# A change to a kernel

A Trainium2 kernel in raw Bass. Each change is traced through the code before it is run; then its result is given, and at the end why.

## The inputs

From the reference program:

~~~python
kernel_name = 'mk_seq_postln_d2_jaxref_r8_0cbe8a'
~~~

The reference program's inputs, by name, type and shape:

~~~text
L0_attn_x: float32 [8, 256, 128]
L0_attn_key_w: float32 [128, 128]
L0_attn_key_b: float32 [128]
L0_attn_vq_w: float32 [256, 128]
L0_attn_out_w: float32 [128, 128]
L0_attn_out_b: float32 [128]
L0_ffn_W: float32 [8, 128, 128]
L0_ffn_b: float32 [8, 128]
L0_ffn_logits: float32 [8]
L0_ffn_u: float32 [8]
L1_attn_projection_1nck: float32 [1, 16, 128, 8]
L1_attn_halves: float32 [16, 28]
L1_attn_diagonals_nk: float32 [16, 8]
L1_attn_mixer_w: float32 [128, 128]
L1_attn_mixer_b: float32 [128]
L1_ffn_w1_w: float32 [512, 128]
L1_ffn_w1_s: float32 [512]
L1_ffn_w2_w: float32 [512, 128]
L1_ffn_w2_s: float32 [512]
L1_ffn_h1_w: float32 [512, 512]
L1_ffn_h1_s: float32 [512]
L1_ffn_h2_w: float32 [512, 512]
L1_ffn_h2_s: float32 [512]
L1_ffn_w3_w: float32 [128, 512]
L1_ffn_w3_s: float32 [128]
~~~

## The kernel

This version passes the check below. Parts that the changes do not touch are left out, as marked.

~~~python
from contextlib import ExitStack
import concourse.bass as bass
from concourse import mybir
F32 = mybir.dt.float32
F32R = mybir.dt.float32r
I32 = mybir.dt.int32
I16 = mybir.dt.int16
BF16 = mybir.dt.bfloat16
ALU = mybir.AluOpType
ACT = mybir.ActivationFunctionType
AX_X = mybir.AxisListType.X
P = 128
SEQS, SEQ = 8, 256
GS = 2
T = GS * SEQ
NT = T // P
NG = SEQS // GS
TPS = SEQ // P
HEADS, HD = 16, 8
OPS = 8
HID = 512
NH = HID // P
EPS = 1e-5
STATES = 4
READS = 4
WARM_UP = 8
CREDIT = 1
RP, B4, B5, LOW, LAST, HIGH0 = HD, 5, 4, 2 * NH - 1, NH + 1, NH
CB = (3 * NH // 2 + 1, 3 * NH // 2)
OB = (NH // 2, NH // 2)
HIGH = 2 * NH
EARLY_LOWS = 2
POOL_GELUS = ((1, range(NH - 1)), (2, range(NH - 2)))
PROJECTIONS = 3
def nth(group, per_group, k):
    return group * per_group + k
PACKS = (
    ("project", (("key_w", P), ("value_w", P), ("query_w", P), ("blocks", P), ("key_b", 1))),
    ("attend", (("rep", HD * P), ("out_b", P), ("out_w_rep", HD * P), ("out_w", P))),
    ("metric", (("ident", P), ("proj", P), ("proj_t", P), ("metric", P), ("mixer_w", P), ("mixer_b", P))),
    ("scales", (("rank", OPS), ("logits", OPS), ("noise", OPS), ("s1", NH), ("s2", NH), ("h1s", NH), ("h2s", NH),
                ("s3", 1))),
    ("mlp", (("w1", HID), ("w2", HID), ("w3", NH * P))),
    ("hidden1", (("h1", NH * HID),)),
    ("hidden2", (("h2", NH * HID),)),
)
def first(group):
    return isinstance(group, int) and group == 0
MLP_PACKS = ("mlp", "hidden1", "hidden2")
MLP_COLUMNS = {"mlp": 2 * HID + NH * P, "hidden1": NH * HID, "hidden2": NH * HID}
def build(nc, x_tok, x_chan, packs, out):
    with ExitStack() as ctx:
        def sb(name, shape, dt=F32):
            return ctx.enter_context(nc.sbuf_tensor(name, shape, dt))
        def bank(name):
            return ctx.enter_context(nc.psum_tensor(name, [P, T], F32))
        def sem(name):
            return ctx.enter_context(nc.semaphore(name))
        lent = {name: sb(name + "_lent", [P, 4 * T]) for name in ("normed", "xT")}
        pack_sb, view = {}, {}
        for pack, parts in PACKS:
# ... lines 62 to 64 left out
            for name, n in parts:
                view[name] = pack_sb[pack][:, at:at + n]
                at += n
        def cut(name, n):
            return view[name].rearrange("p (k c) -> p k c", k=n)
        key_w_sb, value_w_sb, query_w_sb, key_b_sb = view["key_w"], view["value_w"], view["query_w"], view["key_b"]
        rep_sb, blocks_sb, ident_sb = cut("rep", HD), view["blocks"], view["ident"]
        out_w_sb, out_w_rep_sb, out_b_sb = view["out_w"], cut("out_w_rep", HD), view["out_b"]
        rank_sb, logits_sb, noise_sb = view["rank"], view["logits"], view["noise"]
        proj_sb, proj_t_sb, metric_sb = view["proj"], view["proj_t"], view["metric"]
        mixer_w_sb, mixer_b_sb = view["mixer_w"], view["mixer_b"]
        rounded = {pack: sb(f"{pack}_rounded", [P, n], F32R) for pack, n in MLP_COLUMNS.items()}
        mlp_forms = (rounded["mlp"][:], pack_sb["mlp"])
# ... lines 78 to 84 left out
        rep_r = sb("rep_r", [P, HD, P], F32R)
# ... lines 86 to 91 left out
        xT, xt = lent["xT"], sb("xt", [P, T])
        res0 = sb("res0", [P, T])
        keep = sb("keep", [P, NG * T])
        query = sb("query", [P, NG * T])
        value = sb("value", [P, SEQS + GS, SEQ + 1])
        dvalue = sb("dvalue", [P, T])
        dvalue_parts = [sb(f"dvalue_{which}", [P, T], F32R) for which in ("high", "low")]
        state = sb("state", [P, STATES, T])
        read = sb("read", [P, READS, T])
        direct = sb("direct", [P, T])
        normed_lent = [lent["normed"][:, n * T:(n + 1) * T] for n in range(4)]
        xT_lent = [lent["xT"][:, n * T:(n + 1) * T] for n in range(4)]
        total = [sb("total0", [P, T])[:], normed_lent[0], normed_lent[1], xT_lent[2]]
# ... lines 105 to 111 left out
        x3T_parts = [sb(f"x3T_{which}", [P, T], F32R) for which in ("high", "low")]
        res1, res2, res3 = sb("res1", [P, T]), sb("res2", [P, T]), sb("res3", [P, T])
        heads, moved = xT_lent[0], xT_lent[1]
# ... lines 115 to 117 left out
        even, odd = ([sb(f"hid_{n}_{which}", [P, NH, T], F32R) for which in ("high", "low")] for n in ("even", "odd"))
# ... lines 119 to 123 left out
        rep_bank = [bank("rep_bank0"), bank("rep_bank1")]
        y1_bank = bank("y1_bank")
        b4_bank, b5_bank = bank("b4_bank"), bank("b5_bank")
        proj_bank = [bank("proj_bank"), b4_bank]
        c_bank = [bank("c6_bank"), bank("c7_bank")]
        loaded = {pack: sem(pack + "_loaded") for pack, _ in PACKS}
        xT_loaded = [sem(f"xT{g}_loaded") for g in range(NG)]
        xt_loaded, stored = sem("xt_loaded"), sem("stored")
        const_ready, route_step, top_ready, chosen_loaded, pm_ready, pm_copied = (
            sem("const_ready"), sem("route_step"), sem("top_ready"), sem("chosen_loaded"), sem("pm_ready"),
            sem("pm_copied"))
        proj_ready, proj_out = sem("proj_ready"), sem("proj_out")
        sum_ready, direct_ready, attended = sem("sum_ready"), sem("direct_ready"), sem("attended")
        dv_ready, rep_ready, scan_done, read_ready, y1_ready = (
            sem("dv_ready"), sem("rep_ready"), sem("scan_done"), sem("read_ready"), sem("y1_ready"))
# ... lines 139 to 149 left out
        dv_whole, dv_high = sem("dv_whole"), sem("dv_high")
        rep_cast = sem("rep_cast")
# ... lines 152 to 155 left out
        ln_moments = [sem(f"ln{n}_moments") for n in range(4)]
        ln_varied = [sem(f"ln{n}_varied") for n in range(4)]
        ln_rstd = [sem(f"ln{n}_rstd") for n in range(4)]
        ln_out = [sem(f"ln{n}_out") for n in range(4)]
        def tile(j):
            return slice(j * P, (j + 1) * P)
        def y1_sums(a, c):
            return a if c is None else a + c
        def gated_banks(m):
            return ((o_ready, o_free, rep_bank, OB), (c_ready, c_free, c_bank, CB))[m % 2]
        def steps(step, eng):
            step(0, None, None)
            step(1, 0, None)
            with eng.Fori(0, NG - 2) as c:
                step(c + 2, c + 1, c)
            step(None, NG - 1, NG - 2)
            step(None, None, NG - 1)
        block = ctx.enter_context(nc.Block())
        @block.sync
        def _(sp):
            def load_pack(pack):
                sp.dma_start(pack_sb[pack][:], packs[pack]).then_inc(loaded[pack], 16)
            def load_tokens(g):
                sp.dma_start(xt[:].rearrange("p (j c) -> p j c", j=NT),
                             x_tok[bass.ts(g, NT), :, :].rearrange("j p c -> p j c")).then_inc(xt_loaded, 16)
            load_pack("project")
            for g in range(NG):
                at = slice(g * T, (g + 1) * T)
                sp.dma_start(xT[:, at], x_chan[:, at]).then_inc(xT_loaded[g], 16)
                if g == 0:
                    load_pack("scales")
                    load_pack("attend")
            load_tokens(0)
            for pack in ("mlp", "hidden1", "hidden2", "metric"):
                load_pack(pack)
            sp.wait_ge(route_step, 13)
            at = bass.ds(nc.sync.value_load(expert[0:1, 0:1], min_val=0, max_val=OPS - 1), 1)
            for dst, src in ((chosen_w, packs["ffn_w"]), (chosen_b, packs["ffn_b"])):
                sp.dma_start(dst[:].unsqueeze(1), src[at, :, :].rearrange("o p c -> p o c")).then_inc(chosen_loaded, 16)
            with sp.Fori(1, NG) as g:
                sp.wait_ge(res_ready[0], g)
# ... lines 197 to 214 left out
            def residual(n, group, out_, in_, bias):
                view = "p (j c) -> p j c"
                nc.gpsimd.tensor_tensor(out_[:].rearrange(view, j=NT), in_[:].rearrange(view, j=NT),
                                        bias[:].unsqueeze(1).to_broadcast([P, NT, P]), ALU.add).then_inc(res_ready[n], 1)
            def inverse_std(n, group):
                pool.wait_ge(ln_varied[n], nth(group, 1, 1))
                nc.gpsimd.tensor_tensor(rstd[n][:], varied[n][:], power[:], ALU.pow).then_inc(ln_rstd[n], 1)
            def normalise_last(c):
                def tiles(x):
                    return x.rearrange("p (j c) -> p j c", j=NT)
                pool.wait_ge(stored, 16 * (c + CREDIT))
                nc.gpsimd.tensor_tensor(tiles(normed[3]), tiles(total[3]),
                                        moments[3][:, :, 0:1].to_broadcast([P, NT, P]), ALU.subtract).then_inc(centred, 1)
                pool.wait_ge(centred, nth(c, 1, 1))
                pool.wait_ge(ln_rstd[3], nth(c, 1, 1))
                nc.gpsimd.tensor_tensor(tiles(normed[3]), tiles(normed[3]),
                                        rstd[3][:].unsqueeze(2).to_broadcast([P, NT, P]), ALU.mult).then_inc(ln_out[3], NT)
            def low_part(layer, m):
                nc.gpsimd.tensor_tensor(hid_parts[layer][1][:, m, :], hid[:, m, :],
                                        hid_parts[layer][0][:, m, :].bitcast(F32), ALU.subtract).then_inc(low_ready, 1)
            def low_gelu(c, layer, m):
                pool.wait_ge(c_free[m % 2], nth(c, CB[m % 2], NH // 2 * layer + m // 2 + 1) + CREDIT)
                low_part(layer, m)
# ... lines 238 to 275 left out
        def _(act):
            def routing():
                act.wait_ge(route_step, 1)
                nc.scalar.activation(route[:, 1, :], route[:, 0, :], ACT.Exp, accum_out=route[:, 2, 0:1]).then_inc(route_step, 1)
                nc.scalar.activation(route[:, 3, :], noise_sb[:], ACT.Ln).then_inc(route_step, 1)
                act.wait_ge(route_step, 3)
                nc.scalar.activation(route[:, 4, 0:1], route[:, 2, 0:1], ACT.Ln).then_inc(route_step, 1)
                nc.scalar.activation(route[:, 5, :], route[:, 3, :], ACT.Ln, scale=-1.0).then_inc(route_step, 1)
            def projections(numbers):
                for n in numbers:
                    g, k = divmod(n, PROJECTIONS)
                    bank_ = proj_bank[n % 2]
                    act.wait_ge(proj_ready, n + 1)
                    if k == 0:
                        ins = nc.scalar.activation(keep[:, g * T:(g + 1) * T], bank_[:], ACT.Sigmoid, bias=key_b_sb)
                    elif k == 1:
                        ins = nc.scalar.copy(value[:, g * GS:(g + 1) * GS, 1:SEQ + 1],
                                             bank_[:].rearrange("p (s t) -> p s t", s=GS))
                    else:
                        ins = nc.scalar.copy(query[:, g * T:(g + 1) * T], bank_[:])
                    ins.then_inc(proj_out, 1)
                    if n == 1:
                        act.wait_ge(loaded["attend"], 16)
                        nc.scalar.copy(rep_r[:], rep_sb).then_inc(rep_cast, 1)
            def move(b, k, out_, bank_, free, n=T):
                act.wait_ge(b_ready, nth(b, B4 + B5, k))
                nc.scalar.copy(out_, bank_[:, 0:n]).then_inc(free, 1)
            def silu(c, m):
                ready, free, bank_, per = gated_banks(m)
                act.wait_ge(ready[0], nth(c, per[0], m // 2 + 1))
                nc.scalar.activation(gate[:, m, :], bank_[0][:], ACT.Silu, scale=s1_sb[:, m:m + 1]).then_inc(free[0], 1)
            def high_product(c, m):
                free, per = gated_banks(m)[1], gated_banks(m)[3]
                act.wait_ge(free[1], nth(c, per[1], m // 2 + 1) + CREDIT)
                nc.scalar.copy(hid_parts[0][0][:, m, :], hid[:, m, :]).then_inc(high0_ready, 1)
            def round_weights():
                for pack in MLP_PACKS:
                    act.wait_ge(loaded[pack], 16)
                    nc.scalar.copy(rounded[pack][:], pack_sb[pack]).then_inc(weights_ready, 1)
            def sum_low_halves(i):
                pack = MLP_PACKS[i]
                n = MLP_COLUMNS[pack]
                halves = pack_sb[pack].bitcast(I16).rearrange("p (n two) -> p n two", two=2)
                nc.scalar.activation(scratch[i][:, 0:n], halves[:, :, 0], ACT.Abs,
                                     accum_out=low_sums[:, i:i + 1]).then_inc(low_summed, 1)
            def gelu(c, layer, m):
                act.wait_ge(c_ready[m % 2], nth(c, CB[m % 2], NH // 2 * layer + m // 2 + 1))
                scale = (h1s_sb, h2s_sb)[layer - 1][:, m:m + 1]
                nc.scalar.activation(hid_parts[layer][0][:, m, :], c_bank[m % 2][:], ACT.Gelu,
                                     scale=scale).then_inc(gelu_high, 1)
                nc.scalar.activation(hid[:, m, :], c_bank[m % 2][:], ACT.Gelu, scale=scale).then_inc(c_free[m % 2], 1)
            def step(a, b, c):
                if first(a):
                    act.wait_ge(const_ready, 1)
                    nc.scalar.activation(spare[:], ones[:, 0:1], ACT.Sigmoid)
                    act.wait_ge(loaded["project"], 16)
                    act.wait_ge(const_ready, 3)
                    projections(range(0, PROJECTIONS))
                    act.wait_ge(loaded["scales"], 16)
                    routing()
                    round_weights()
                    for i in range(len(MLP_PACKS)):
                        sum_low_halves(i)
                    projections(range(PROJECTIONS, 2 * PROJECTIONS))
                if first(b):
                    act.wait_ge(pm_ready, 1)
                    nc.scalar.copy(proj_metric[:], proj_bank[0][:, 0:P]).then_inc(pm_copied, 1)
                    projections(range(2 * PROJECTIONS, 3 * PROJECTIONS))
                if c is not None:
                    gelu(c, 1, 0)
                    act.wait_ge(ln_out[2], nth(c, NT, NT))
                    nc.scalar.copy(res3[:], normed[2]).then_inc(res_ready[3], 1)
                    for m in range(1, NH):
                        gelu(c, 1, m)
# ... lines 350 to 353 left out
                if c is not None:
                    gelu(c, 2, 0)
                if b is not None:
                    move(b, 7, mixed[:].rearrange("p s c -> p (s c)"), b4_bank, b4_free, GS * P)
                if first(b):
                    projections(range(3 * PROJECTIONS, NG * PROJECTIONS - 1))
                if c is not None:
                    for m in range(1, NH):
                        gelu(c, 2, m)
                if b is not None:
                    move(b, 9, x3T_parts[0][:], b4_bank, x3_high)
                if b is not None and c is not None:
                    nc.scalar.activation(spare[:], ones[:, 0:1], ACT.Silu)
                if c is not None:
                    act.wait_ge(c_ready[0], nth(c, CB[0], CB[0]))
                    nc.scalar.activation(narrowed, c_bank[0][:], ACT.Copy, scale=s3_sb[:, 0:1]).then_inc(c_free[0], 1)
                if b is not None:
# ... lines 371 to 388 left out
        def _(dve):
            def shifted_logits():
                v = nc.vector
                dve.wait_ge(loaded["scales"], 16)
                v.reduce_max(route[:, 6, 0:1], logits_sb[:], AX_X).then_inc(top_ready, 1)
                dve.wait_ge(top_ready, 1)
                v.tensor_scalar(route[:, 0, :], logits_sb[:], route[:, 6, 0:1], None, ALU.subtract).then_inc(route_step, 1)
            def route_on(k):
                v = nc.vector
                dve.wait_ge(route_step, 5 + k)
                if k == 0:
                    ins = v.tensor_scalar(route[:, 7, :], route[:, 0, :], route[:, 4, 0:1], None, ALU.subtract)
                elif k == 1:
                    ins = v.tensor_tensor(route[:, 8, :], route[:, 7, :], route[:, 5, :], ALU.subtract)
                elif k == 2:
                    ins = v.reduce_max(route[:, 9, 0:1], route[:, 8, :], AX_X)
                elif k == 3:
                    ins = v.tensor_scalar(route[:, 10, :], route[:, 8, :], route[:, 9, 0:1], None, ALU.is_equal)
                elif k == 4:
                    ins = v.tensor_tensor(route[:, 11, :], route[:, 10, :], rank_sb[:], ALU.mult)
                elif k == 5:
                    ins = v.reduce_max(route[:, 12, 0:1], route[:, 11, :], AX_X)
                elif k == 6:
                    ins = v.tensor_scalar(route[:, 13, 0:1], route[:, 12, 0:1], 1.0, -1.0, ALU.max, ALU.mult)
                else:
                    ins = v.tensor_scalar(expert[:], route[:, 13, 0:1], float(OPS), None, ALU.add)
                ins.then_inc(route_step, 1)
            def rounding_flag():
                dve.wait_ge(flag_ready, 1)
                nc.vector.reduce_max(route[:, 15, 0:1], proj_bank[0][:, P:P + len(MLP_PACKS)], AX_X).then_inc(flag_ready, 1)
                dve.wait_ge(flag_ready, 2)
                nc.vector.tensor_scalar(fits_flag[:], route[:, 15, 0:1], 0.0, None, ALU.is_equal).then_inc(flag_ready, 1)
            def norm_sum(n, group, ready, value_, bank_, summed, sums):
                dve.wait_ge(ready, value_)
                dve.wait_ge(res_ready[n], nth(group, 1, 1))
                nc.vector.tensor_tensor(total[n][:], bank_[:], (res0, res1, res2, res3)[n][:],
                                        ALU.add).then_inc(summed, 1)
                dve.wait_ge(summed, sums)
            def norm_stats(n):
                for j in range(NT):
                    ins = nc.vector.bn_stats(stats[n][:, j, :], total[n][:, tile(j)])
                ins.then_inc(ln_stats[n], 1)
            def norm_aggregate(n, group):
                dve.wait_ge(const_ready, 3)
                dve.wait_ge(ln_stats[n], nth(group, 1, 1))
                for j in range(NT):
                    ins = nc.vector.bn_aggr(moments[n][:, j, :], stats[n][:, j, :])
                ins.then_inc(ln_moments[n], 1)
                dve.wait_ge(ln_moments[n], nth(group, 1, 1))
                nc.vector.tensor_scalar(varied[n][:], moments[n][:, :, 1], EPS, None, ALU.add).then_inc(ln_varied[n], 1)
            def norm_out(n, group):
                dve.wait_ge(ln_rstd[n], nth(group, 1, 1))
                if n == 2 and not first(group):
                    dve.wait_ge(res_ready[3], group)
                for j in range(NT):
                    nc.vector.tensor_scalar(normed[n][:, tile(j)], total[n][:, tile(j)], moments[n][:, j, 0:1],
                                            rstd[n][:, j:j + 1], ALU.subtract, ALU.mult).then_inc(ln_out[n], 1)
            def value_steps(a):
                seqs = bass.ts(a, GS)
                nc.vector.tensor_tensor(dvalue[:].rearrange("p (s t) -> p s t", s=GS), value[:, seqs, 0:SEQ],
                                        value[:, seqs, 1:SEQ + 1], ALU.subtract).then_inc(dv_whole, 1)
            def scan(a, e):
                dve.wait_ge(rep_ready, nth(a, RP, e + 1))
                if not first(a) or e >= STATES:
                    dve.wait_ge(read_ready, nth(a, RP, e + 1 - STATES))
                for s in range(GS):
                    at = slice(s * SEQ, (s + 1) * SEQ)
                    ins = nc.vector.tensor_tensor_scan(state[:, e % STATES, at], rep_bank[e % 2][:, at],
                                                       keep[:, bass.ds(a * T + s * SEQ, SEQ)], 0.0, ALU.add, ALU.mult)
                ins.then_inc(scan_done, 1)
            def read_state(a, e):
                dve.wait_ge(scan_done, nth(a, RP, e + 1))
                if not first(a) or e >= READS:
                    dve.wait_ge(attended, nth(a, RP, e + 1 - READS))
                nc.vector.tensor_tensor(read[:, e % READS, :], state[:, e % STATES, :], query[:, bass.ts(a, T)],
                                        ALU.mult).then_inc(read_ready, 1)
            def product(c, m):
                ready, free, bank_, per = gated_banks(m)
                dve.wait_ge(ready[1], nth(c, per[1], m // 2 + 1))
                dve.wait_ge(free[0], nth(c, per[0], m // 2 + 1) + CREDIT)
                nc.vector.scalar_tensor_tensor(hid[:, m, :], bank_[1][:], s2_sb[:, m:m + 1], gate[:, m, :],
                                               ALU.mult, ALU.mult).then_inc(free[1], 1)
            def low_last_gelu(c, layer, m):
                dve.wait_ge(c_free[m % 2], nth(c, CB[m % 2], NH // 2 * layer + m // 2 + 1) + CREDIT)
                nc.vector.tensor_tensor(hid_parts[layer][1][:, m, :], hid[:, m, :],
                                        hid_parts[layer][0][:, m, :].bitcast(F32), ALU.subtract).then_inc(low_last, 1)
            def low_x3T(b):
                dve.wait_ge(x3_high, nth(b, 1, 1))
                nc.vector.tensor_tensor(x3T_parts[1][:], b4_bank[:], x3T_parts[0][:].bitcast(F32),
                                        ALU.subtract).then_inc(b4_free, 1)
            def low_products(c):
                for m in range(NH // 2, NH):
                    dve.wait_ge(high0_ready, nth(c, HIGH0, m + 1))
                    nc.vector.tensor_tensor(hid_parts[0][1][:, m, :], hid[:, m, :],
                                            hid_parts[0][0][:, m, :].bitcast(F32), ALU.subtract).then_inc(low_last, 1)
            def step(a, b, c):
                if a is not None:
                    if first(a):
                        shifted_logits()
                        dve.wait_ge(const_ready, 3)
                        dve.wait_ge(proj_out, 2)
                    if first(b):
                        dve.wait_ge(proj_out, 2 * PROJECTIONS)
                    if first(a) or first(b):
                        value_steps(a)
                    dve.wait_ge(dv_whole, nth(a, 1, 1))
                    nc.vector.tensor_copy(dvalue_parts[0][:], dvalue[:]).then_inc(dv_high, 1)
                    dve.wait_ge(dv_high, nth(a, 1, 1))
                    nc.vector.tensor_tensor(dvalue_parts[1][:], dvalue[:], dvalue_parts[0][:].bitcast(F32),
                                            ALU.subtract).then_inc(dv_ready, 1)
                if a is not None:
                    dve.wait_ge(sum_ready, nth(a, 1, 1))
                    if first(a):
                        dve.wait_ge(proj_out, 3)
                    nc.vector.tensor_tensor(direct[:].rearrange("p (s t) -> p s t", s=GS),
                                            proj_bank[0][:].rearrange("p (s t) -> p s t", s=GS),
                                            value[:, bass.ts(a, GS), 1:SEQ + 1], ALU.mult).then_inc(direct_ready, 1)
                    scan(a, 0)
                    scan(a, 1)
# ... lines 508 to 531 left out
                        if not (c is not None and e == 3):
                            read_state(a, e - 1)
                        if first(a):
                            route_on(2 * e - 3)
                if c is not None:
                    low_last_gelu(c, 1, NH - 1)
                if first(b):
                    dve.wait_ge(proj_out, 3 * PROJECTIONS - 1)
                    value_steps(a + 1)
                if a is not None:
                    scan(a, 5)
                    if first(a):
                        route_on(6)
                    read_state(a, 4)
                    if first(a):
# ... lines 547 to 551 left out
                                            ALU.mult).then_inc(b5_free, 1)
                if a is not None:
                    for e in range(6, HD):
                        scan(a, e)
                        read_state(a, e - 1)
                    read_state(a, HD - 1)
                if a is not None and c is not None:
                    value_steps(a + 1)
                if first(b):
                    rounding_flag()
                if b is not None:
                    norm_sum(2, b, b_ready, nth(b, B4 + B5, 8), b5_bank, ln_sum[2], nth(b, 1, 1))
                    norm_stats(2)
# ... lines 565 to 578 left out
                if b is not None and not first(b):
                    low_x3T(b)
                if first(b):
                    product(b, 0)
                    product(b, 1)
                if a is not None:
                    norm_out(0, a)
                if first(b):
                    dve.wait_ge(proj_out, PROJECTIONS * NG)
                if b is not None and not first(b):
                    product(b, 0)
                if c is not None:
                    norm_sum(3, c, turned_ready, nth(c, 1, 1), y1_bank, y1_summed,
# ... lines 592 to 607 left out
        def _(pe):
            def project(n):
                g, k = divmod(n, PROJECTIONS)
                if k == 0:
                    pe.wait_ge(xT_loaded[g], 16)
                if n >= 2:
                    pe.wait_ge(proj_out, n - 1)
                if n == 4:
                    pe.wait_ge(direct_ready, 1)
                if n == 2 * PROJECTIONS:
                    pe.wait_ge(pm_copied, 1)
                if n == 2 * PROJECTIONS + 1:
                    pe.wait_ge(b4_free, 1)
                if n == 3 * PROJECTIONS:
                    pe.wait_ge(b4_free, B4 - 1)
                if n == 3 * PROJECTIONS + 2:
                    pe.wait_ge(b4_free, B4)
                if n == 3 * PROJECTIONS + 1:
                    pe.wait_ge(flag_ready, 2)
                nc.tensor.matmul(proj_bank[n % 2][:], (key_w_sb, value_w_sb, query_w_sb)[k],
                                 xT[:, g * T:(g + 1) * T], start=True, stop=True).then_inc(proj_ready, 1)
            def sum_query(a):
                if first(a):
                    pe.wait_ge(proj_out, 3)
                else:
                    pe.wait_ge(direct_ready, a)
                nc.tensor.matmul(proj_bank[0][:], blocks_sb, query[:, bass.ts(a, T)], start=True,
                                 stop=True).then_inc(sum_ready, 1)
            def replicate(a, e):
                if e == 0:
                    pe.wait_ge(dv_ready, nth(a, 1, 1))
                if not first(a) or e >= 2:
                    pe.wait_ge(scan_done, nth(a, RP, e - 1))
                nc.tensor.matmul(rep_bank[e % 2][:], rep_r[:, e, :], dvalue_parts[0][:], start=True, stop=False)
                nc.tensor.matmul(rep_bank[e % 2][:], rep_r[:, e, :], dvalue_parts[1][:], start=False,
                                 stop=True).then_inc(rep_ready, 1)
            def attend(a, c, e):
                pe.wait_ge(read_ready, nth(a, RP, e + 1))
                if e == 0 and not first(a):
                    pe.wait_ge(y1_summed, y1_sums(a, c))
                for j in range(NT):
                    ins = nc.tensor.matmul(y1_bank[:, tile(j)], read[:, e % READS, tile(j)], out_w_rep_sb[:, e, :],
                                           start=(e == 0 and j == 0), stop=False, skip_group_check=True)
                ins.then_inc(attended, 1)
            def attend_direct(a):
                pe.wait_ge(direct_ready, nth(a, 1, 1))
                for j in range(NT):
                    ins = nc.tensor.matmul(y1_bank[:, tile(j)], direct[:, tile(j)], out_w_sb[:],
                                           start=False, stop=(j == NT - 1), skip_group_check=True)
                ins.then_inc(y1_ready, 1)
            def transposes(b, n):
                for j in range(NT):
                    pe.wait_ge(ln_out[n], nth(b, NT, j + 1))
                    ins = nc.tensor.transpose(b4_bank[:, tile(j)], normed[n][:, tile(j)], ident_sb[:])
                ins.then_inc(b_ready, 1)
            def per_tile(bank_, src, w):
                for j in range(NT):
                    ins = nc.tensor.matmul(bank_[:, tile(j)], src[:, tile(j)], w(j), start=True, stop=True)
                return ins
            def by_parts(bank_, weights, inputs, ready=({}, {})):
                last = len(weights[0]) - 1
                def product_(k, i):
                    if k in ready[i]:
                        pe.wait_ge(*ready[i][k])
                    moving = inputs[i][k] if exact[0] == 0 else inputs[i][k].bitcast(F32)
                    return nc.tensor.matmul(bank_[:], weights[exact[0]][k], moving, start=(k == 0 and i == 0),
                                            stop=(k == last and i == 1))
# ... lines 675 to 683 left out
            def swiglu(c, m, groups_done):
                ready, free, bank_, per = gated_banks(m)
                if m == 0:
                    pe.wait_ge(scan_done, RP * groups_done)
                ready_parts = ({}, {})
                if m == 0:
                    ready_parts = ({0: (x3_high, nth(c, 1, 1))}, {0: (b4_free, nth(c, B4, B4))})
                for i, w in ((0, w1_forms), (1, w2_forms)):
                    pe.wait_ge(free[i], nth(c, per[i], m // 2) + CREDIT)
                    by_parts(bank_[i], [[w[n][:, tile(m)]] for n in range(2)],
                             [[x3T_parts[n][:]] for n in range(2)], ready_parts).then_inc(ready[i], 1)
            def gelus_ready(c, layer):
                high = {k: (gelu_high, nth(c, HIGH, NH * (layer - 1) + k + 1)) for k in range(NH)}
                chunks = POOL_GELUS[layer - 1][1]
                low = {k: (low_ready, nth(c, LOW, NH // 2 + (NH - 1) * (layer - 1) + k + 1)) for k in chunks}
                for k in range(len(chunks), NH):
                    low[k] = (low_last, nth(c, LAST, LAST - (0 if layer == 2 else 2) - (NH - 1 - k)))
                return high, low
            def hidden(c, layer, m):
                ready = ({}, {})
                if m == 0 and layer == 1:
                    ready = ({k: (high0_ready, nth(c, HIGH0, k + 1)) for k in range(NH)},
                             {k: (low_ready, nth(c, LOW, k + 1)) if k < NH // 2 else
                              (low_last, nth(c, LAST, k - NH // 2 + 1)) for k in range(NH)})
                if m == 0 and layer == 2:
                    ready = gelus_ready(c, 1)
                pe.wait_ge(c_free[m % 2], nth(c, CB[m % 2], NH // 2 * layer + m // 2) + CREDIT)
                by_parts(c_bank[m % 2], [[w[:, k, tile(m)] for k in range(NH)] for w in h_forms[layer - 1]],
                         [[x[:, k, :] for k in range(NH)] for x in hid_parts[layer - 1]],
                         ready).then_inc(c_ready[m % 2], 1)
            def narrow(c):
                pe.wait_ge(c_free[0], nth(c, CB[0], CB[0] - 1) + CREDIT)
                by_parts(c_bank[0], [[w[:, k, :] for k in range(NH)] for w in w3_forms],
                         [[x[:, k, :] for k in range(NH)] for x in hid_parts[2]],
                         gelus_ready(c, 2)).then_inc(c_ready[0], 1)
            def turn_back(a, c):
                pe.wait_ge(c_free[0], nth(c, CB[0], CB[0]) + CREDIT)
                pe.wait_ge(y1_summed, y1_sums(NG if a is None else a + 1, c))
                for j in range(NT):
                    ins = nc.tensor.transpose(y1_bank[:, tile(j)], narrowed[:, tile(j)], ident_sb[:])
                ins.then_inc(turned_ready, 1)
            def step(a, b, c):
                if first(a):
                    pe.wait_ge(loaded["project"], 16)
                    for n in range(PROJECTIONS):
                        project(n)
                if c is not None:
                    groups_done = NG if a is None else a
                    swiglu(c, 2, groups_done)
                    swiglu(c, 3, groups_done)
                if b is not None:
                    if first(b):
                        pe.wait_ge(chosen_loaded, 32)
# ... lines 737 to 739 left out
                    per_tile(b5_bank, x1T, lambda j: chosen_w[:]).then_inc(b_ready, 1)
                if a is not None:
                    if first(b):
                        pe.wait_ge(proj_out, 2 * PROJECTIONS)
                    sum_query(a)
                    if first(a):
                        pe.wait_ge(loaded["attend"], 16)
                        pe.wait_ge(rep_cast, 1)
                if c is not None:
                    hidden(c, 1, 0)
                    hidden(c, 1, 1)
                if a is not None:
                    for i in range(2):
                        if c is not None:
                            pe.wait_ge(o_free[i], nth(c, OB[i], OB[i]) + CREDIT)
                        replicate(a, i)
                if first(b):
                    pe.wait_ge(direct_ready, 2)
                    nc.tensor.matmul(proj_bank[0][:, 0:P], proj_t_sb, metric_sb, start=True,
                                     stop=True).then_inc(pm_ready, 1)
                    for n in range(2 * PROJECTIONS, 3 * PROJECTIONS):
                        project(n)
                if c is not None:
                    hidden(c, 1, 2)
                    hidden(c, 1, 3)
                if a is not None:
                    replicate(a, 2)
                    attend(a, c, 0)
                    replicate(a, 3)
                    attend(a, c, 1)
                if b is not None:
                    if first(b):
                        pe.wait_ge(proj_out, 3 * PROJECTIONS)
                    transposes(b, 1)
                if a is not None:
# ... lines 775 to 827 left out
                if first(b):
                    pe.wait_ge(proj_out, PROJECTIONS * NG - 1)
                if c is not None:
                    hidden(c, 2, 2)
# ... lines 832 to 836 left out
                if c is not None and b is not None:
                    swiglu(b, 0, NG if a is None else a + 1)
                if first(b):
                    return
                if a is not None:
                    if first(a):
                        for n in range(PROJECTIONS, 2 * PROJECTIONS):
                            project(n)
                        pe.wait_ge(loaded["metric"], 16)
                        pe.wait_ge(proj_out, 2 * PROJECTIONS)
                    if b is not None:
                        pe.wait_ge(b4_free, nth(b, B4, B4))
                    transposes(a, 0)
                if c is not None:
# ... lines 851 to 853 left out
            def end_of_second_step():
                swiglu(0, 0, 2)
                swiglu(0, 1, 2)
                project(3 * PROJECTIONS + 2)
                pe.wait_ge(proj_out, PROJECTIONS * NG)
                pe.wait_ge(b4_free, B4)
                transposes(1, 0)
            def with_weights(form):
                exact[0] = form
                end_of_second_step()
                with nc.tensor.Fori(0, NG - 2) as c:
                    step(c + 2, c + 1, c)
                step(None, NG - 1, NG - 2)
                step(None, None, NG - 1)
# ... lines 868 to 883 left out
def kernel(L0_attn_x, L0_attn_key_w, L0_attn_key_b, L0_attn_vq_w, L0_attn_out_w, L0_attn_out_b, L0_ffn_W, L0_ffn_b,
# ... lines 885 to 890 left out
    def rows(v):
        return np.broadcast_to(np.asarray(v).reshape(1, -1), (P, np.asarray(v).size))
    def per_chunk(v):
        return np.asarray(v).reshape(NH, P).T
    def contracted(w):
        return np.asarray(w).T.reshape(NH, P, -1).transpose(1, 0, 2)
    x = np.asarray(L0_attn_x).reshape(-1, P)
    vq = np.asarray(L0_attn_vq_w)
    out_t = np.asarray(L0_attn_out_w).T
    out_rep = np.broadcast_to(out_t.reshape(HEADS, 1, HD, P), (HEADS, HD, HD, P)).reshape(P, HD, P)
    rep = np.zeros((HEADS, HD, HD, HEADS, HD), np.float32)
    for h in range(HEADS):
        for e in range(HD):
            rep[h, e, e, h, :] = 1.0
    blocks = np.kron(np.eye(HEADS, dtype=np.float32), np.ones((HD, HD), np.float32))
    metric = np.zeros((HEADS, HD, HEADS, HD), np.float32)
    upper, lower = np.triu_indices(HD, k=1)
    for h in range(HEADS):
        metric[h, upper, h, lower] = np.asarray(L1_attn_halves)[h]
        metric[h, lower, h, upper] = np.asarray(L1_attn_halves)[h]
        metric[h, np.arange(HD), h, np.arange(HD)] = np.asarray(L1_attn_diagonals_nk)[h]
    proj = np.asarray(L1_attn_projection_1nck)[0].transpose(1, 0, 2).reshape(P, P)
    parts = {
        "key_w": np.asarray(L0_attn_key_w).T,
        "key_b": np.asarray(L0_attn_key_b).reshape(P, 1),
        "value_w": vq[:P].T,
        "query_w": vq[P:].T,
        "out_w": out_t,
        "out_w_rep": out_rep,
        "out_b": rows(L0_attn_out_b),
        "rep": rep.reshape(P, HD, P),
        "blocks": blocks,
        "ident": np.eye(P, dtype=np.float32),
        "rank": rows(np.arange(OPS, 0, -1, dtype=np.float32)),
        "logits": rows(L0_ffn_logits),
        "noise": rows(L0_ffn_u),
        "proj": proj,
# ... lines 928 to 949 left out
    ins = {name: nc.dram_tensor(name, a.shape, mybir.dt.from_np(a.dtype), kind="ExternalInput").ap()
           for name, a in arrays.items()}
    out = nc.dram_tensor("out", arrays["x_tok"].shape, F32, kind="ExternalOutput").ap()
# ... lines 953 to 956 left out
~~~

## The check

Each version is built for the chip and then run in the instruction-level simulator with its race detector on. The run must end, and the outputs must be finite and agree with the reference within bounds. A version can fail by a data race, a semaphore race, a deadlock, NaN or inf, wrong values, a read of memory that it has not written, or a refusal by the build. The simulator fills memory that was never written with NaN and refuses most reads of bytes that still belong to an earlier tile.

## Change 1, to the kernel above

~~~diff
--- before.py
+++ after.py
@@ -35,9 +35,11 @@
 def nth(group, per_group, k):
     return group * per_group + k
 PACKS = (
-    ("project", (("key_w", P), ("value_w", P), ("query_w", P), ("blocks", P), ("key_b", 1))),
-    ("attend", (("rep", HD * P), ("out_b", P), ("out_w_rep", HD * P), ("out_w", P))),
-    ("metric", (("ident", P), ("proj", P), ("proj_t", P), ("metric", P), ("mixer_w", P), ("mixer_b", P))),
+    ("project", (("key_w", P), ("value_w", P), ("query_w", P), ("key_b", 1))),
+    ("heads", (("rows_of", HD * HEADS), ("head_sum", P))),
+    ("attend", (("out_b", P), ("out_w_rep", HD * P), ("out_w", P))),
+    ("metric", (("ident", P), ("proj", P), ("proj_t", P), ("metric", P), ("mixer_w", P), ("mixer_b", P),
+                ("blocks", P))),
     ("scales", (("rank", OPS), ("logits", OPS), ("noise", OPS), ("s1", NH), ("s2", NH), ("h1s", NH), ("h2s", NH),
                 ("s3", 1))),
     ("mlp", (("w1", HID), ("w2", HID), ("w3", NH * P))),
@@ -68,7 +70,7 @@
         def cut(name, n):
             return view[name].rearrange("p (k c) -> p k c", k=n)
         key_w_sb, value_w_sb, query_w_sb, key_b_sb = view["key_w"], view["value_w"], view["query_w"], view["key_b"]
-        rep_sb, blocks_sb, ident_sb = cut("rep", HD), view["blocks"], view["ident"]
+        rows_of_sb, head_sum_sb, blocks_sb, ident_sb = cut("rows_of", HD), view["head_sum"], view["blocks"], view["ident"]
         out_w_sb, out_w_rep_sb, out_b_sb = view["out_w"], cut("out_w_rep", HD), view["out_b"]
         rank_sb, logits_sb, noise_sb = view["rank"], view["logits"], view["noise"]
         proj_sb, proj_t_sb, metric_sb = view["proj"], view["proj_t"], view["metric"]
@@ -95,7 +97,7 @@
         query = sb("query", [P, NG * T])
         value = sb("value", [P, SEQS + GS, SEQ + 1])
         dvalue = sb("dvalue", [P, T])
-        dvalue_parts = [sb(f"dvalue_{which}", [P, T], F32R) for which in ("high", "low")]
+        dvalue_parts = [sb(f"dvalue_{which}", [P, T], F32R) for which in ("first", "second")]
         state = sb("state", [P, STATES, T])
         read = sb("read", [P, READS, T])
         direct = sb("direct", [P, T])
@@ -159,6 +161,8 @@
         ln_out = [sem(f"ln{n}_out") for n in range(4)]
         def tile(j):
             return slice(j * P, (j + 1) * P)
+        def half(i):
+            return slice(i * P // 2, (i + 1) * P // 2)
         def y1_sums(a, c):
             return a if c is None else a + c
         def gated_banks(m):
@@ -183,6 +187,7 @@
                 at = slice(g * T, (g + 1) * T)
                 sp.dma_start(xT[:, at], x_chan[:, at]).then_inc(xT_loaded[g], 16)
                 if g == 0:
+                    load_pack("heads")
                     load_pack("scales")
                     load_pack("attend")
             load_tokens(0)
@@ -294,9 +299,13 @@
                     else:
                         ins = nc.scalar.copy(query[:, g * T:(g + 1) * T], bank_[:])
                     ins.then_inc(proj_out, 1)
-                    if n == 1:
-                        act.wait_ge(loaded["attend"], 16)
-                        nc.scalar.copy(rep_r[:], rep_sb).then_inc(rep_cast, 1)
+            def high_values(a):
+                act.wait_ge(dv_whole, nth(a, 1, 1))
+                if not first(a):
+                    act.wait_ge(rep_ready, nth(a, RP, 0))
+                for i in range(2):
+                    at = half(i)
+                    nc.scalar.copy(dvalue_parts[i][at, :], dvalue[at, :]).then_inc(dv_high, 1)
             def move(b, k, out_, bank_, free, n=T):
                 act.wait_ge(b_ready, nth(b, B4 + B5, k))
                 nc.scalar.copy(out_, bank_[:, 0:n]).then_inc(free, 1)
@@ -328,15 +337,20 @@
                 if first(a):
                     act.wait_ge(const_ready, 1)
                     nc.scalar.activation(spare[:], ones[:, 0:1], ACT.Sigmoid)
+                    act.wait_ge(loaded["heads"], 16)
+                    nc.scalar.copy(rep_r[:].rearrange("p e (h d) -> p e h d", h=HEADS),
+                                   rows_of_sb.unsqueeze(3).to_broadcast([P, HD, HEADS, HD])).then_inc(rep_cast, 1)
+                    act.wait_ge(const_ready, 3)
                     act.wait_ge(loaded["project"], 16)
-                    act.wait_ge(const_ready, 3)
                     projections(range(0, PROJECTIONS))
+                    high_values(a)
+                    projections(range(PROJECTIONS, 2 * PROJECTIONS))
                     act.wait_ge(loaded["scales"], 16)
                     routing()
                     round_weights()
                     for i in range(len(MLP_PACKS)):
                         sum_low_halves(i)
-                    projections(range(PROJECTIONS, 2 * PROJECTIONS))
+                    high_values(a + 1)
                 if first(b):
                     act.wait_ge(pm_ready, 1)
                     nc.scalar.copy(proj_metric[:], proj_bank[0][:, 0:P]).then_inc(pm_copied, 1)
@@ -357,8 +371,12 @@
                     move(b, 7, mixed[:].rearrange("p s c -> p (s c)"), b4_bank, b4_free, GS * P)
                 if first(b):
                     projections(range(3 * PROJECTIONS, NG * PROJECTIONS - 1))
-                if c is not None:
-                    for m in range(1, NH):
+                    high_values(a + 1)
+                if c is not None:
+                    gelu(c, 2, 1)
+                    if a is not None:
+                        high_values(a + 1)
+                    for m in range(2, NH):
                         gelu(c, 2, m)
                 if b is not None:
                     move(b, 9, x3T_parts[0][:], b4_bank, x3_high)
@@ -447,6 +465,12 @@
                 seqs = bass.ts(a, GS)
                 nc.vector.tensor_tensor(dvalue[:].rearrange("p (s t) -> p s t", s=GS), value[:, seqs, 0:SEQ],
                                         value[:, seqs, 1:SEQ + 1], ALU.subtract).then_inc(dv_whole, 1)
+            def low_values(a):
+                for i in range(2):
+                    at = half(i)
+                    dve.wait_ge(dv_high, nth(a, 2, i + 1))
+                    nc.vector.tensor_tensor(dvalue_parts[i][half(1 - i), :], dvalue[at, :],
+                                            dvalue_parts[i][at, :].bitcast(F32), ALU.subtract).then_inc(dv_ready, 1)
             def scan(a, e):
                 dve.wait_ge(rep_ready, nth(a, RP, e + 1))
                 if not first(a) or e >= STATES:
@@ -487,15 +511,8 @@
                         shifted_logits()
                         dve.wait_ge(const_ready, 3)
                         dve.wait_ge(proj_out, 2)
-                    if first(b):
-                        dve.wait_ge(proj_out, 2 * PROJECTIONS)
-                    if first(a) or first(b):
                         value_steps(a)
-                    dve.wait_ge(dv_whole, nth(a, 1, 1))
-                    nc.vector.tensor_copy(dvalue_parts[0][:], dvalue[:]).then_inc(dv_high, 1)
-                    dve.wait_ge(dv_high, nth(a, 1, 1))
-                    nc.vector.tensor_tensor(dvalue_parts[1][:], dvalue[:], dvalue_parts[0][:].bitcast(F32),
-                                            ALU.subtract).then_inc(dv_ready, 1)
+                        low_values(a)
                 if a is not None:
                     dve.wait_ge(sum_ready, nth(a, 1, 1))
                     if first(a):
@@ -535,9 +552,6 @@
                             route_on(2 * e - 3)
                 if c is not None:
                     low_last_gelu(c, 1, NH - 1)
-                if first(b):
-                    dve.wait_ge(proj_out, 3 * PROJECTIONS - 1)
-                    value_steps(a + 1)
                 if a is not None:
                     scan(a, 5)
                     if first(a):
@@ -555,7 +569,11 @@
                         scan(a, e)
                         read_state(a, e - 1)
                     read_state(a, HD - 1)
-                if a is not None and c is not None:
+                if a is not None:
+                    if first(a):
+                        dve.wait_ge(proj_out, 2 * PROJECTIONS - 1)
+                    if first(b):
+                        dve.wait_ge(proj_out, 3 * PROJECTIONS - 1)
                     value_steps(a + 1)
                 if first(b):
                     rounding_flag()
@@ -582,6 +600,7 @@
                     product(b, 0)
                     product(b, 1)
                 if a is not None:
+                    low_values(a + 1)
                     norm_out(0, a)
                 if first(b):
                     dve.wait_ge(proj_out, PROJECTIONS * NG)
@@ -631,15 +650,14 @@
                     pe.wait_ge(proj_out, 3)
                 else:
                     pe.wait_ge(direct_ready, a)
-                nc.tensor.matmul(proj_bank[0][:], blocks_sb, query[:, bass.ts(a, T)], start=True,
+                nc.tensor.matmul(proj_bank[0][:], head_sum_sb, query[:, bass.ts(a, T)], start=True,
                                  stop=True).then_inc(sum_ready, 1)
             def replicate(a, e):
-                if e == 0:
-                    pe.wait_ge(dv_ready, nth(a, 1, 1))
+                if e % (HD // 2) == 0:
+                    pe.wait_ge(dv_ready, nth(a, 2, 1 + e // (HD // 2)))
                 if not first(a) or e >= 2:
                     pe.wait_ge(scan_done, nth(a, RP, e - 1))
-                nc.tensor.matmul(rep_bank[e % 2][:], rep_r[:, e, :], dvalue_parts[0][:], start=True, stop=False)
-                nc.tensor.matmul(rep_bank[e % 2][:], rep_r[:, e, :], dvalue_parts[1][:], start=False,
+                nc.tensor.matmul(rep_bank[e % 2][:], rep_r[:, e, :], dvalue_parts[e // (HD // 2)][:], start=True,
                                  stop=True).then_inc(rep_ready, 1)
             def attend(a, c, e):
                 pe.wait_ge(read_ready, nth(a, RP, e + 1))
@@ -727,6 +745,7 @@
                     pe.wait_ge(loaded["project"], 16)
                     for n in range(PROJECTIONS):
                         project(n)
+                    pe.wait_ge(loaded["heads"], 16)
                 if c is not None:
                     groups_done = NG if a is None else a
                     swiglu(c, 2, groups_done)
@@ -743,7 +762,6 @@
                         pe.wait_ge(proj_out, 2 * PROJECTIONS)
                     sum_query(a)
                     if first(a):
-                        pe.wait_ge(loaded["attend"], 16)
                         pe.wait_ge(rep_cast, 1)
                 if c is not None:
                     hidden(c, 1, 0)
@@ -753,6 +771,9 @@
                         if c is not None:
                             pe.wait_ge(o_free[i], nth(c, OB[i], OB[i]) + CREDIT)
                         replicate(a, i)
+                if first(a):
+                    project(PROJECTIONS)
+                    project(PROJECTIONS + 1)
                 if first(b):
                     pe.wait_ge(direct_ready, 2)
                     nc.tensor.matmul(proj_bank[0][:, 0:P], proj_t_sb, metric_sb, start=True,
@@ -764,6 +785,9 @@
                     hidden(c, 1, 3)
                 if a is not None:
                     replicate(a, 2)
+                    if first(a):
+                        project(PROJECTIONS + 2)
+                        pe.wait_ge(loaded["attend"], 16)
                     attend(a, c, 0)
                     replicate(a, 3)
                     attend(a, c, 1)
@@ -840,8 +864,6 @@
                     return
                 if a is not None:
                     if first(a):
-                        for n in range(PROJECTIONS, 2 * PROJECTIONS):
-                            project(n)
                         pe.wait_ge(loaded["metric"], 16)
                         pe.wait_ge(proj_out, 2 * PROJECTIONS)
                     if b is not None:
@@ -898,10 +920,10 @@
     vq = np.asarray(L0_attn_vq_w)
     out_t = np.asarray(L0_attn_out_w).T
     out_rep = np.broadcast_to(out_t.reshape(HEADS, 1, HD, P), (HEADS, HD, HD, P)).reshape(P, HD, P)
-    rep = np.zeros((HEADS, HD, HD, HEADS, HD), np.float32)
-    for h in range(HEADS):
-        for e in range(HD):
-            rep[h, e, e, h, :] = 1.0
+    of_values = np.arange(P).reshape(HEADS, HD).T.reshape(-1)
+    rows_of = np.zeros((2, HD // 2, HEADS, HD, HEADS), np.float32)
+    for e in range(HD):
+        rows_of[:, e % (HD // 2), :, e, :] = np.eye(HEADS, dtype=np.float32)
     blocks = np.kron(np.eye(HEADS, dtype=np.float32), np.ones((HD, HD), np.float32))
     metric = np.zeros((HEADS, HD, HEADS, HD), np.float32)
     upper, lower = np.triu_indices(HD, k=1)
@@ -913,12 +935,13 @@
     parts = {
         "key_w": np.asarray(L0_attn_key_w).T,
         "key_b": np.asarray(L0_attn_key_b).reshape(P, 1),
-        "value_w": vq[:P].T,
+        "value_w": vq[:P][of_values].T,
         "query_w": vq[P:].T,
-        "out_w": out_t,
+        "out_w": out_t[of_values],
         "out_w_rep": out_rep,
         "out_b": rows(L0_attn_out_b),
-        "rep": rep.reshape(P, HD, P),
+        "rows_of": rows_of,
+        "head_sum": blocks[:, of_values],
         "blocks": blocks,
         "ident": np.eye(P, dtype=np.float32),
         "rank": rows(np.arange(OPS, 0, -1, dtype=np.float32)),
~~~

### Trace

1. Hunks in order.
- PACKS: new pack `heads` (`rows_of` 128 columns, `head_sum` 128). `rep` is gone, and `blocks` moves from `project` to `metric`.
- Views are renamed, and `dvalue_parts` gets new names.
- `half(i)` is added, giving partitions 0:64 and 64:128.
- SP loads `heads` before `scales`.
- ACT: the `rep_r` copy moves to the front, and `high_values` writes the upper parts (`dv_high`, 2 per group). Projections 3..5 come earlier.
- ACT: `high_values(a + 1)` is placed in step 0, step 1 and the loop.
- DVE: `low_values` is added (`dv_ready`, 2 per group). `value_steps(a + 1)` comes after the last `read_state`, and two `proj_out` waits move or go.
- PE: `head_sum_sb` replaces blocks in `sum_query`, `replicate` becomes one matmul, and `project(3..5)` is spread through step 0. A `heads` wait is added and the `attend` wait moves.
- Host: `of_values`, `rows_of`, `head_sum`, and permuted `value_w` and `out_w`.

2. Does the permutation agree everywhere? `np.arange(P).reshape(HEADS, HD).T.reshape(-1)` puts channel h*8+e at position e*16+h. So value partition e*16+h holds element e of head h, and partitions 0:64 hold e=0..3. `head_sum = blocks[:, of_values]` as stationary operand gives output row e*16+h the query sum of head h. `direct` multiplies that by the permuted value, and `out_t[of_values]` contracts it in the same order. `out_w_rep` multiplies `read`, whose partitions remain h*8+d, and it stays unpermuted. These agree.

3. Does one matmul still sum high and low? `rows_of` flattens to partition (half, e%4, h), with free index (e, h'). For e=1 the nonzero rows are 16+h and 80+h. `dvalue_parts[0]` holds the high part at 0:64 and the low part of the same rows, shifted, at 64:128. Row 16+h is high(e=1) and row 80+h is its low part. For e=5, `dvalue_parts[1]` has high at 64:128, so row 80+h is high(5), and low(5) is at row 16+h. The `unsqueeze(3).to_broadcast` spreads h' to columns h'*8+d, the old layout. The single matmul has `start=True, stop=True` and all 128 rows written. Correct.

4. Are the new operands legal? In `low_values` both inputs start at the same partition (0, or 64 for i=1), and only the output starts in the other half. The Trainium skill's page on VectorE gives a hang condition that needs two SBUF tensor inputs starting in different quadrants; that is not the case here. The output changes quadrant, which only holds the instruction. Rounded outputs are F32R tensors, and `.bitcast(F32)` is on the read. The ACT copy has three free dims. `rep` drops 1024 columns and `heads` adds 256, so space shrinks.

5. Group 0 start. ACT needs `heads`, `const_ready` 3, `project`, then projections 0..2 raise `proj_out` to 3. `high_values(0)` waits `dv_whole` 1; DVE issues that after `scales`, `const_ready` 3 and `proj_out` 2. `dv_high` goes 1, 2, and `low_values(0)` waits 1 then 2, raising `dv_ready` 1, 2. `replicate(0, 0)` waits `nth(0, 2, 1)`=1 and `replicate(0, 4)` waits 2. PE has waited `loaded["heads"]` before `sum_query` and `rep_cast` before replicating. No cycle.

6. Projections 3..5 on PE. `project(3)` waits `proj_out` 2, so bank 1's projection 1 was read. `project(4)` waits `proj_out` 3 and `direct_ready` 1, so bank 0 is free of both ACT and the DVE read. `project(5)` waits `proj_out` 4. It sits behind `replicate(0, 2)`, which needs `scan_done` 1. Can routing close a cycle? ACT runs `routing()` after projection 5. DVE issues direct, scan 0 and scan 1 before the marked omission and any printed `route_on`, so PE's needs are met first. The move of `loaded["attend"]` keeps it before `attend(a, c, 0)`, the first `out_w_rep` read on PE.

7. Was the removed DVE wait `proj_out` 6 needed? Value group 1 is projection 4: `value_steps(1)` waits `2 * PROJECTIONS - 1`=5. Query group 1 is projection 5. DVE reads it in `read_state(1, ·)` after `sum_ready` 2, and PE's `sum_query(1)` follows its own wait on 6. Keep is projection 3. In step 1, `value_steps(2)` waits 8, and value 2 is projection 7. `value_steps(3)` in the loop follows the step-1 wait on 12. Each read has an order.

8. Overwrites of the parts. `high_values(1)` waits `dv_whole` 2 and `rep_ready` `nth(1, 8, 0)`=8, so all eight readers of group 0 completed. Those readers waited for `dv_ready` 1 and 2, so DVE's old low reads and writes are also done. `low_values(1)` waits `dv_high` 3 and 4 and inherits that order. `dvalue` itself: `value_steps(2)` follows `low_values(1)` on DVE, which waited for both ACT copies, and DVE's own reads are done because the group 1 scans before `value_steps(2)` waited for `replicate(1, 4)`, which waits `dv_ready` 4. In a middle trip, a=2: `high_values(3)` waits 4 and 24, `low_values(3)` waits 7 and 8, and `replicate(3, 4)` waits `dv_ready` 8. Sound.

9. Last trip, a=3: `value_steps(4)` reads sequences 8 and 9 of the ten-sequence `value`. The old code ran that same read in the loop. `high_values(4)` waits `dv_whole` 5 and `rep_ready` 32; both arrive. No `replicate` matmul reads its result.

10. Does the ACT wait in step 0 block? DVE reaches `value_steps(1)` after `read_state(0, 7)`, needing scans, `attended`, `proj_out` 5 and route steps whose ACT work precedes `high_values(1)`. `low_values(1)` then precedes `norm_out(0, 0)`, and no transpose result is needed by ACT before `high_values(1)`.

11. Step 1: ACT does projections 9 and 10, then `high_values(2)`. `project(10)` waits `flag_ready` 2, raised by `rounding_flag`, which follows `value_steps(2)`; that needs only `proj_out` 8. `product(0, 0)` and `product(0, 1)` need swiglu and thus `x3_high` from `move(b, 9, ...)`, after `high_values(2)`. That copy needs `dv_whole` 3 and `rep_ready` 16, both upstream of the products. No cycle.

12. Loop: `high_values(a + 1)` sits between gelu(2,1) and gelu(2,2). It needs DVE past `read_state(a, 7)`. A cycle would need a scan or replicate that depends on gelu(2,2). `hidden(c, 2, 2)` is printed after the omitted PE block; the positions of the last replicates and of some DVE low parts are left out, so this is closed only partly.

13. `blocks_sb` now arrives with `metric`; its remaining uses are in left-out lines, as is the reshaping of the five-dimensional `rows_of` into the pack. PE waits for `metric` at the end of step 0, before the second layer's work. No fault can be read from these.

14. Weighing: layout, counts, banks and buffer reuse all close. The riskiest new access is ACT's early overwrite of `dvalue_parts`, closed by `act.wait_ge(rep_ready, nth(a, RP, 0))`. The remaining risk is a deadlock through unseen loop lines. The forecast is a pass.

Verdict before the run: it passes the check (chance of passing: 88 in 100).

### Result

The version passed the check. It also gave the right result on a Trainium2 chip.

## Why change 1 passed

A near version failed with a data race:

~~~text
RaceCondition: Single-core race (core 0)
READ(dvalue_first) without proper synchronization with prior op WRITE(dvalue_first) which is Activation instruction #24, but this READ is only synchronized with Activation instructions through #23.
Prior Instruction I-309 : ACT TensorCopy wait:S[rep_ready]>=8 out=[dt.float32r@dvalue_first_set:[[512, 64], [1, 512]]] in=[dt.float32@dvalue_set:[[512, 64], [1, 512]]]  update:S[dv_high]++1
[cut]
~~~

From that version to this one:

~~~diff
--- before.py
+++ after.py
@@ -353,5 +353,4 @@
                     high_values(a + 1)
                 if first(b):
-                    high_values(a)
                     act.wait_ge(pm_ready, 1)
                     nc.scalar.copy(proj_metric[:], proj_bank[0][:, 0:P]).then_inc(pm_copied, 1)
~~~

The easiest place to break was the reuse of `dvalue_parts`: ACT writes the high parts, DVE writes the low parts and PE reads both. The passing version calls `high_values` once per group. In step 0 ACT calls `high_values(a + 1)`, so group 1's copies raise `dv_high` to 3 and 4, the values `low_values(1)` waits for. The reuse of the buffer is held by `act.wait_ge(rep_ready, nth(a, RP, 0))`, which is 8 for group 1.

The near version also ran `high_values(a)` in step 1, where a is 1, so group 1 was copied twice. The second copy waits only for `dv_whole` 2, which the first copy already waited for, and `rep_ready` 8, which group 0's eight replications meet. Nothing makes it wait for group 1's `replicate` matmuls. I-309 carries `wait:S[rep_ready]>=8` and writes 64 partitions of `dvalue_first`. It is likely the repeated copy. The message does not name the reader: likely a group 1 `replicate` matmul.

By the code, the repeat would also raise `dv_high` to 5 and 6, the counts of `low_values(2)` (that effect not run). The deciding rule comes from the code: one pair of increments per group and no rewrite before that group's readers are done. The message confirms the missing order.

The trace in hindsight. The forecast was right. Step 8 decided it: 8 for `rep_ready`, 3 and 4 for `dv_high`, and 7, 8, 24 and 8 for group 3 all recount correctly. The trace did not state that each group has exactly one `high_values` call, the property that the near version broke, though its walk of steps 0, 1 and the loop implies it. Steps 6, 11, 12 and 13 lean on left-out lines; step 12 called its check partial. The pass settles, for the simulator, the doubts about a loop deadlock and about `blocks` arriving later with `metric`. The chip run gave the right result too.

To carry over. When buffer writes move to another engine and are issued one group ahead, count the calls per group over the first, second and loop steps. Check that each rewrite waits for the previous readers and that the increments match the per-group count.
